# A change to a kernel

A Trainium2 kernel in raw Bass. Each change is traced through the code before it is run; then its result is given, and at the end why.

## The inputs

From the reference program:

~~~python
kernel_name = 'mk_decoder_postln_d1_seqx_r4_e58c83'
~~~

The reference program's inputs, by name, type and shape:

~~~text
x: float32 [4, 512, 512]
ctx_2048: float32 [4, 1601, 512]
mask_BxS2_bk0: bool [4, 1601]
L0_attn_Wq: float32 [512, 512]
L0_attn_Wk: float32 [512, 512]
L0_attn_Wv: float32 [512, 512]
L0_attn_Wo: float32 [512, 512]
L0_ffn_gate_w: float32 [16, 512]
L0_ffn_expert_bias: float32 [16]
L0_ffn_w_gate: float32 [16, 256, 512]
L0_ffn_w_up: float32 [16, 256, 512]
L0_ffn_w_down: float32 [16, 512, 256]
L0_ffn_sw_gate: float32 [256, 512]
L0_ffn_sw_up: float32 [256, 512]
L0_ffn_sw_down: float32 [512, 256]
~~~

## The kernel

This version passes the check below. Parts that the changes do not touch are left out, as marked.

~~~python
from contextlib import ExitStack
import numpy as np
import concourse.bass as bass
from concourse import mybir
F32 = mybir.dt.float32
F32R = mybir.dt.float32r
BF16 = mybir.dt.bfloat16
U8 = mybir.dt.uint8
U32 = mybir.dt.uint32
I32 = mybir.dt.int32
ALU = mybir.AluOpType
ACT = mybir.ActivationFunctionType
AX = mybir.AxisListType.X
P = 128
B, T, D = 4, 512, 512
NH, HD = 16, 32
M = 1601
E, I, TOPK = 16, 256, 4
EPS = 1e-5
MASKED = -1e30
TT = T // P
NT = B * TT
DC = D // P
IC = I // P
HG = NH * HD // P
# ... lines 26 to 28 left out
MQ = 402
MP = 4 * MQ
MC = -(-M // P)
ML = MP - (MC - 1) * P
MR = M - (MC - 1) * P
# ... lines 34 to 37 left out
def self_attention(nc, sem, rows, xT, x, wqkvT, woT, rope, gather_x1):
    with ExitStack() as ctx:
        def sb(name, shape, dt=F32):
            return ctx.enter_context(nc.sbuf_tensor(name, shape, dt))
# ... lines 42 to 77 left out
        scored, maxed, max_hi, max_lo = sem("scored"), sem("maxed"), sem("max_hi"), sem("max_lo")
# ... lines 79 to 83 left out
        NG = B * HG
        assert HG == TT
# ... lines 86 to 88 left out
        def weight_load(n):
# ... lines 90 to 92 left out
            assert (slot, n) == (1, DC) and HG * GW + HG * D <= 3 * HG * GW
# ... lines 94 to 101 left out
        def groups(body, finish):
            def run(eng):
                for hg in range(HG):
                    body(0, hg, hg == 0, False)
                with eng.Fori(1, B - 1) as b:
                    for hg in range(HG):
                        body(b, hg, False, False)
                for hg in range(HG):
                    body(B - 1, hg, False, hg == HG - 1)
                finish()
            return run
        with nc.Block() as block:
            @block.sync
            def _(sp):
# ... lines 116 to 127 left out
                with sp.Fori(1, B) as b:
# ... lines 129 to 131 left out
            def _(pool):
# ... lines 133 to 141 left out
                nc.gpsimd.affine_select(out=mask_qk[:, :], in_=mask_qk[:, :], compare_op=ALU.is_ge, fill=MASKED,
                                        base=0, pattern=[[-1, P]], channel_multiplier=1).then_inc(const_pool, 1)
                nc.gpsimd.affine_select(out=mask_kq[:, :], in_=mask_kq[:, :], compare_op=ALU.is_ge, fill=MASKED,
                                        base=0, pattern=[[1, P]], channel_multiplier=-1).then_inc(const_pool, 1)
                def lo_x(b):
                    pool.wait_ge(x_hi, b + 1)
                    nc.gpsimd.tensor_tensor(x_sp[:, 1, :, :], x_raw[:, :, :], x_sp[:, 0, :, :].bitcast(F32),
                                            ALU.subtract).then_inc(x_lo, 1)
                def lo_q(g):
                    pool.wait_ge(q_hi, g + 1)
                    src, _, hi, lo = split_places(0)
                    nc.gpsimd.tensor_tensor(lo, src, hi.bitcast(F32), ALU.subtract).then_inc(q_lo, 1)
                def lo_out(g, hg):
                    pool.wait_ge(o_hi, g + 1)
                    nc.gpsimd.tensor_tensor(o_sp[:, 1, hg, :], o_f[:, :], o_sp[:, 0, hg, :].bitcast(F32),
                                            ALU.subtract).then_inc(o_lo, 1)
                def group(b, hg, first, last):
# ... lines 159 to 163 left out
                    if hg == HG - 2 and not (isinstance(b, int) and b == B - 1):
# ... lines 165 to 167 left out
                groups(group, lambda: lo_out(NG - 1, HG - 1))(pool)
            @block.scalar
            def _(act):
# ... lines 171 to 189 left out
                def group(b, hg, first, last):
# ... lines 191 to 215 left out
                    if hg == HG - 2 and not (isinstance(b, int) and b == B - 1):
# ... lines 217 to 225 left out
                groups(group, lambda: hi_out(NG - 1, HG - 1))(act)
            @block.vector
            def _(dve):
# ... lines 229 to 232 left out
                for n in range(W_LOADS):
                    dve.wait_ge(w_hi, n + 1)
                    _, place, hi, lo = weight_load(n)
                    nc.vector.tensor_tensor(lo, place, hi.bitcast(F32), ALU.subtract).then_inc(w_lo, 1)
                def rotate(g):
# ... lines 238 to 240 left out
                    for s in range(2):
                        part = slice(s * QK // 2, (s + 1) * QK // 2)
                        nc.vector.tensor_tensor(qk_cos[:, s, :, :], proj_ps[:, :, part], cos_t[:, :, :],
                                                ALU.mult).then_inc(roped, 1)
                        swapped = proj_ps[:, :, part].rearrange("p t (n two) -> p t n two", two=2)[:, :, :, ::-1]
                        nc.vector.tensor_tensor(qk_sin[:, s, :, :].rearrange("p t (n two) -> p t n two", two=2),
                                                swapped, sin_t[:, :, :].rearrange("p t (n two) -> p t n two", two=2),
                                                ALU.mult).then_inc(roped, 1)
# ... lines 249 to 256 left out
                    nc.vector.tensor_tensor(lo, src, hi.bitcast(F32), ALU.subtract).then_inc(k_lo, 1)
# ... lines 258 to 272 left out
                def finish_out(g):
                    dve.wait_ge(den_inv, g * 3 + 3)
                    nc.vector.tensor_tensor(o_f[:, :], o_ps[:, :], o_f[:, :], ALU.mult).then_inc(o_scaled, 1)
# ... lines 276 to 283 left out
                def group(b, hg, first, last):
# ... lines 285 to 290 left out
                    for qt in range(TT):
                        for h in range(GH):
                            n = qt * GH + h
                            dve.wait_ge(scored, g * GH * TT + n + 1)
# ... lines 295 to 305 left out
                    nc.vector.tensor_scalar(neg_max[:, :, :, 0], row_max[:, :, :], -1.0, None,
                                            ALU.mult).then_inc(max_hi, 1)
                    dve.wait_ge(max_hi, g + 1)
                    nc.vector.scalar_tensor_tensor(neg_max[:, :, :, 1], row_max[:, :, :], -1.0,
                                                   neg_max[:, :, :, 0].bitcast(F32), ALU.mult, ALU.subtract
# ... lines 311 to 319 left out
                def finish():
                    for part in range(3):
                        invert_sums(NG - 1, part)
                    finish_out(NG - 1)
                    add_residual(B - 1)
# ... lines 325 to 329 left out
            def _(pe):
# ... lines 331 to 350 left out
                def scores(g, qt, half):
                    w = (qt + 1) * P
                    for h in range(2 * half, 2 * half + 2):
                        n = qt * GH + h
                        if qt == 0:
                            pe.wait_ge(q_stacked, g * GH + h + 1)
                            pe.wait_ge(k_stacked, g * GH + h + 1)
                        if n >= 2:
                            pe.wait_ge(maxed, g * GH * TT + n - 1)
                        else:
                            pe.wait_ge(exped, g * GH * TT)
                        wide = max(w, 2 * P)
                        nc.tensor.matmul(score_ps[:, n % 2, 0:wide], q_st[0:3 * HD, h, qt * P:w],
                                         k_st[0:3 * HD, h, 0:wide], start=True, stop=False)
                        nc.tensor.matmul(score_ps[:, n % 2, w - P:w], ident_b[:, :], mask_qk[:, :],
                                         start=False, stop=True).then_inc(scored, 1)
# ... lines 367 to 392 left out
                def group(b, hg, first, last):
# ... lines 394 to 411 left out
                    for n in range(2 * TT):
                        scores(g, n // 2, n % 2)
# ... lines 414 to 447 left out
                groups(group, lambda: project_out(B - 1))(pe)
def layer_norm(nc, sem, ctx, rows, name, by_scalar=False):
# ... lines 450 to 455 left out
    rooted, inverted, normed = sem(name + "_rooted"), sem(name + "_inverted"), sem(name + "_normed")
# ... lines 457 to 459 left out
    def aggregate(dve, b):
        if b == 0:
            nc.vector.memset(eps[:, :], EPS).then_inc(eps_set, 1)
        for t in range(b * TT, b * TT + TT):
            dve.wait_ge(gathered, t + 1)
            nc.vector.bn_aggr(mean_var[:, t, :], stats[:, t, :]).then_inc(aggregated, 1)
    def root(act, b):
        mine = slice(b * TT, b * TT + TT)
        act.wait_ge(eps_set, 1)
        act.wait_ge(aggregated, b * TT + TT)
        nc.scalar.activation(rstd[:, mine], mean_var[:, mine, 1], ACT.Sqrt, bias=eps[:, 0:1]).then_inc(rooted, 1)
    def normalise(dve, b):
        mine = slice(b * TT, b * TT + TT)
        dve.wait_ge(aggregated, b * TT + TT)
        nc.vector.tensor_scalar(half_v[:, mine], mean_var[:, mine, 1], EPS, -0.5, ALU.add, ALU.mult
                                ).then_inc(inverted, 1)
        dve.wait_ge(rooted, b + 1)
        nc.vector.reciprocal(rstd[:, mine], rstd[:, mine]).then_inc(inverted, 1)
        for n in range(2):
            dve.wait_ge(inverted, b * 5 + 2 + n)
            nc.vector.tensor_tensor(half_v[:, mine], half_v[:, mine], rstd[:, mine], ALU.mult).then_inc(inverted, 1)
        dve.wait_ge(inverted, b * 5 + 4)
        nc.vector.scalar_tensor_tensor(rstd[:, mine], half_v[:, mine], 1.5, rstd[:, mine], ALU.add, ALU.mult
                                       ).then_inc(inverted, 1)
        dve.wait_ge(inverted, b * 5 + 5)
        if by_scalar:
            nc.vector.scalar_tensor_tensor(half_v[:, mine], mean_var[:, mine, 0], -1.0, rstd[:, mine],
                                           ALU.mult, ALU.mult).then_inc(shifted, 1)
            return
        for t in range(b * TT, b * TT + TT):
            nc.vector.tensor_scalar(rows[:, t, :], rows[:, t, :], mean_var[:, t, 0:1], rstd[:, t:t + 1],
                                    ALU.subtract, ALU.mult).then_inc(normed, 1)
    def root_and_scale(act, b):
        root(act, b)
        act.wait_ge(shifted, b + 1)
        for t in range(b * TT, b * TT + TT):
            nc.scalar.activation(rows[:, t, :], rows[:, t, :], ACT.Identity, bias=half_v[:, t:t + 1],
                                 scale=rstd[:, t:t + 1]).then_inc(normed, 1)
    return gather, aggregate, root_and_scale if by_scalar else root, normalise, normed
def cross_attention(nc, sem, rows, x1_norm, ctxT, ctx_rows, mask, gather_x2):
    with ExitStack() as ctx:
        def sb(name, shape, dt=F32):
            return ctx.enter_context(nc.sbuf_tensor(name, shape, dt))
        _, aggregate, root, normalise, normed = x1_norm
        RING = 3
        raw = sb("raw", [P, RING, M])
        ct = sb("ct", [P, 2, DC, MP], F32R)
        cr = sb("cr", [P, 2, MC, D], F32R)
        x1_t = sb("x1_t", [P, 2, DC, T], F32R)
        mask_u8 = sb("mask_u8", [1, MP], U8)
        mask_bias = sb("mask_bias", [1, 2, MP], BF16)
        any_kept = sb("any_kept", [1, 1])
        weigh = sb("weigh", [P, MP])
# ... lines 513 to 521 left out
        raw_in = [sem(f"c_raw_in{slot}") for slot in range(RING)]
        mask_in = sem("c_mask_in")
        consts, zeroed = sem("c_consts"), sem("c_zeroed")
        raw_hi = sem("c_raw_hi")
        raw_lo_v, raw_lo_p = sem("c_raw_lo_v"), sem("c_raw_lo_p")
        bias_set, any_found, kept_done = sem("c_bias_set"), sem("c_any_found"), sem("c_kept_done")
        scored, maxed, exped, inverted = sem("c_scored"), sem("c_maxed"), sem("c_exped"), sem("c_inverted")
        turned, hi_done, lo_done = sem("c_turned"), sem("c_hi_done"), sem("c_lo_done")
        read_out, written = sem("c_read_out"), sem("c_written")
        SCALE = float(D) ** -0.5
        GR = M // D
        row_groups = [(c, min(c + GR, MC - 1)) for c in range(0, MC - 1, GR)] + [(MC - 1, MC)]
        LOADS = DC + len(row_groups)
# ... lines 535 to 541 stand in the diff
            if t + TT < NT:
                turns.append(("x", t + TT))
        place_in_turns = {what: k for k, what in enumerate(turns)}
        def places(n):
            if n < DC:
                return raw[:, n % RING, 0:M], ct[:, 0, n, 0:M], ct[:, 1, n, 0:M]
            c0, c1 = row_groups[n - DC]
            k = P if c1 < MC else MR
            return (raw[0:k, n % RING, 0:(c1 - c0) * D],
                    *(cr[0:k, part, c0:c1, :].rearrange("p c d -> p (c d)") for part in range(2)))
# ... lines 552 to 562 stand in the diff
                cols = slice(what[1] % TT * P, (what[1] % TT + 1) * P)
                return bank.rearrange("p (c q) -> p c q", c=DC), *(x1_t[:, part, :, cols] for part in range(2))
            c0, c1 = TG[what[2]]
            k = P if c1 < MC else ML
            return (bank[0:k, 0:(c1 - c0) * P],
                    *(weigh_t[0:k, part, c0:c1, :].rearrange("p c q -> p (c q)") for part in range(2)))
        with nc.Block() as block:
            @block.sync
            def _(sp):
                def load(b, n):
                    dst = places(n)[0]
                    if n < DC:
                        sp.dma_start(dst, ctxT[b, :, n, :]).then_inc(raw_in[n % RING], 16)
                    elif n < LOADS - 1:
                        c0, c1 = row_groups[n - DC]
                        sp.dma_start(dst.rearrange("p (c d) -> p c d", d=D),
                                     ctx_rows[b, c0 * P:c1 * P, :].rearrange("(c p) d -> p c d", p=P)
# ... lines 580 to 607 stand in the diff
                        nc.gpsimd.tensor_tensor(lo, src, hi.bitcast(F32), ALU.subtract).then_inc(raw_lo_p, 1)
            @block.scalar
            def _(act):
                def hi_context(b, n):
                    act.wait_ge(raw_in[n % RING], loaded(b, n))
                    if n < DC:
                        act.wait_ge(scored, b * TT)
                    else:
                        act.wait_ge(read_out, b * TT)
                    src, hi, _ = places(n)
                    nc.scalar.activation(hi, src, ACT.Copy).then_inc(raw_hi, 1)
                def hi_turned(what):
                    act.wait_ge(turned, place_in_turns[what] + 1)
                    if what[0] == "w":
                        act.wait_ge(read_out, what[1])
                    elif what[1] >= TT:
                        act.wait_ge(scored, what[1] - TT + 1)
                    src, hi, _ = turned_place(what)
                    nc.scalar.activation(hi, src, ACT.Copy).then_inc(hi_done, 1)
                def exponentials(n):
                    qt = n % TT
                    act.wait_ge(maxed, n * 2 + 2)
                    if n >= 1:
                        act.wait_ge(turned, place_in_turns["w", n - 1, NG - 1] + 1)
# ... lines 632 to 634 left out
                def tile(n):
                    b, qt = n // TT, n % TT
                    if qt == 0:
                        hi_context(b, DC)
                        hi_context(b, DC + 1)
                    hi_turned(("w", n, 0))
                    hi_turned(("w", n, 1))
                    if qt == 0:
                        hi_context(b, DC + 2)
                    hi_turned(("w", n, 2))
                    if qt == 0:
                        hi_context(b, DC + 3)
                    hi_turned(("w", n, 3))
                    if qt == 0:
                        hi_context(b, DC + 4)
                    if n + TT < NT:
                        hi_turned(("x", n + TT))
                    if qt == TT - 2 and b + 1 < B:
                        hi_context(b + 1, 0)
                    if n + 1 < NT:
                        exponentials(n + 1)
# ... lines 656 to 669 stand in the diff
            @block.vector
            def _(dve):
                def lo_context(b, n):
                    src, hi, lo = places(n)
                    dve.wait_ge(raw_hi, b * LOADS + n + 1)
                    nc.vector.tensor_tensor(lo, src, hi.bitcast(F32), ALU.subtract).then_inc(raw_lo_v, 1)
                def lo_turned(what):
                    dve.wait_ge(hi_done, place_in_turns[what] + 1)
                    src, hi, lo = turned_place(what)
# ... lines 679 to 693 stand in the diff
                    if qt == 0:
                        nc.vector.tensor_copy(kept[:, :], score_ps[:, 0, MQ:MQ + 1]).then_inc(kept_done, 1)
                    nc.vector.tensor_reduce(stat[:, qt % 2, 0:1], score_ps[:, :, 0:MQ],
                                            mybir.AxisListType.XY, ALU.max).then_inc(maxed, 1)
                    dve.wait_ge(maxed, n * 2 + 1)
                    nc.vector.tensor_scalar(stat[:, qt % 2, 1:2], stat[:, qt % 2, 0:1], 0.1 * MASKED, -SCALE,
                                            ALU.max, ALU.mult).then_inc(maxed, 1)
                def invert(n):
# ... lines 702 to 709 left out
                    nc.vector.tensor_tensor(stat[:, qt % 2, 3:4], stat[:, qt % 2, 3:4], kept[:, :],
                                            ALU.mult).then_inc(inverted, 1)
                def write(n):
# ... lines 713 to 715 left out
                    nc.vector.scalar_tensor_tensor(row, out_ps[:, n % 2, :], stat[:, n % 2, 3:4], row,
                                                   ALU.mult, ALU.add).then_inc(written, 1)
                    dve.wait_ge(written, n + 1)
                    gather_x2(n)
                def tile(n):
# ... lines 721 to 724 left out
                    if qt == 0:
                        lo_context(b, DC)
                        lo_context(b, DC + 1)
                    lo_turned(("w", n, 0))
                    lo_turned(("w", n, 1))
                    if qt == 0:
                        lo_context(b, DC + 2)
                    lo_turned(("w", n, 2))
                    if qt == 0:
                        lo_context(b, DC + 3)
                    lo_turned(("w", n, 3))
                    if n + 1 < NT:
                        maximum(n + 1)
                    if qt == 0:
                        lo_context(b, DC + 4)
                    if n + TT < NT:
# ... lines 741 to 768 stand in the diff
                write(NT - 1)
            @block.tensor
            def _(pe):
                def turn(what):
                    k = place_in_turns[what]
                    if k >= 2:
# ... lines 775 to 781 stand in the diff
                    else:
                        c0, c1 = TG[what[2]]
                        pe.wait_ge(exped, what[1] + 1)
                        for c in range(c0, c1):
                            rest = P if c < MC - 1 else ML
                            mm = nc.tensor.transpose(turn_ps[0:rest, k % 2, (c - c0) * P:(c - c0 + 1) * P],
                                                     weigh[:, c * P:c * P + rest], ident[:, :])
                    mm.then_inc(turned, 1)
                def scores(n, behind):
                    b, qt = n // TT, n % TT
                    pe.wait_ge(exped, n)
                    pe.wait_ge(lo_done, place_in_turns["x", n] + 1)
                    if qt == 0:
                        pe.wait_ge(any_found, b + 1)
                        pe.wait_ge(bias_set, b + 1)
                        nc.tensor.matmul(score_ps[:, 0, MQ:MQ + 1], ones_f[:, :], any_kept[:, :], start=True,
                                         stop=True)
                    if qt == 1:
                        pe.wait_ge(kept_done, b + 1)
                    for f in range(4):
                        nc.tensor.matmul(score_ps[:, f, 0:MQ], ones_b[:, :], mask_bias[:, b % 2, f * MQ:(f + 1) * MQ],
                                         start=True, stop=False)
                    for c in range(DC):
                        if qt == 0:
                            pe.wait_ge(*split(b, c))
                        for xs, cs in PASSES:
                            for f in range(4):
                                mm = nc.tensor.matmul(score_ps[:, f, 0:MQ], x1_t[:, xs, c, qt * P:(qt + 1) * P],
                                                      ct[:, cs, c, f * MQ:(f + 1) * MQ], start=False,
                                                      stop=(c == DC - 1 and (xs, cs) == PASSES[-1]))
                        if c == DC - 1:
                            mm.then_inc(scored, 1)
                        for what in behind[c]:
                            turn(what)
                def read(n, first, last):
# ... lines 817 to 819 left out
                    for c in range(first, last):
                        k = P if c < MC - 1 else ML
                        pe.wait_ge(lo_done, place_in_turns["w", n, c // 4] + 1)
                        if qt == 0:
                            pe.wait_ge(*split(b, min(DC + c // GR, LOADS - 1)))
                        for m, (ws, cs) in enumerate(PASSES):
                            mm = nc.tensor.matmul(out_ps[:, n % 2, :], weigh_t[0:k, ws, c, :], cr[0:k, cs, c, :],
                                                  start=(c == 0 and m == 0), stop=(c == MC - 1 and m == 2))
# ... lines 828 to 836 stand in the diff
                    read(n, 0, MC)
                turn(("w", NT - 1, 0))
                turn(("w", NT - 1, 1))
                for i, (c0, c1) in enumerate(TG):
                    read(NT - 1, c0, c1)
                    if i + 2 < NG:
                        turn(("w", NT - 1, i + 2))
def route(nc, sem, rows, x2_norm, gate_wT, expert_bias, x2_rows, plan, load_shared, hi_shared):
    slot_of, weight_of, token_at, expert_at = plan
    _, x2_aggregate, x2_root, x2_normalise, x2_normed = x2_norm
    with ExitStack() as ctx:
        def sb(name, shape, dt=F32):
            return ctx.enter_context(nc.sbuf_tensor(name, shape, dt))
        MARKS = 4
        N_TILES = T * B // SLOTS
# ... lines 852 to 867 left out
        assert 2 ** 4 == E
# ... lines 869 to 891 left out
        gate_in, consts = sem("r_gate_in"), sem("r_consts")
# ... lines 893 to 895 left out
        scored, step, ranks = sem("r_scored"), sem("r_step"), sem("r_ranks")
# ... lines 897 to 900 left out
        with nc.Block() as block:
            @block.sync
            def _(sp):
                sp.wait_ge(consts, CONSTS)
# ... lines 905 to 907 left out
                for b in range(B):
# ... lines 909 to 911 left out
                sp.wait_ge(x2_out, B * 16)
            @block.gpsimd
            def _(pool):
                nc.gpsimd.memset(ident[:, :], 1.0).then_inc(consts, 1)
                nc.gpsimd.memset(earlier[:, :], 1.0).then_inc(consts, 1)
                nc.gpsimd.memset(ones_b[:, :], 1.0).then_inc(consts, 1)
                nc.gpsimd.memset(gw[:, :, :], 0.0).then_inc(consts, 1)
                for table, pattern, up in ((count, [[1, P]], 0), (steps_of, [[SLOTS, N_TILES]], 0),
                                           (token_id, [[P, NT]], 1)):
                    nc.gpsimd.iota(table[:, :], pattern=pattern, base=0, channel_multiplier=up,
                                   allow_small_or_imprecise_dtypes=True).then_inc(consts, 1)
                pool.wait_ge(consts, 7)
                nc.gpsimd.affine_select(out=ident[:, :], in_=ident[:, :], compare_op=ALU.is_equal, fill=0.0,
                                        base=0, pattern=[[-1, P]], channel_multiplier=1).then_inc(consts, 1)
                nc.gpsimd.affine_select(out=earlier[:, :], in_=earlier[:, :], compare_op=ALU.is_ge, fill=0.0,
                                        base=-1, pattern=[[1, P]], channel_multiplier=-1).then_inc(consts, 1)
            @block.scalar
            def _(act):
                for b in range(B):
# ... lines 931 to 940 left out
                for b in range(B):
                    if b + 1 < B:
# ... lines 943 to 948 left out
                    nc.scalar.activation(score[:, b * TT:(b + 1) * TT, :],
                                         score_ps[:, :].rearrange("p (t e) -> p t e", e=P)[:, :, 0:E],
                                         ACT.Sigmoid).then_inc(scored, 1)
# ... lines 952 to 961 left out
            def _(dve):
# ... lines 963 to 966 left out
                def choose():
                    dve.wait_ge(scored, B)
# ... lines 969 to 980 left out
                    dve.wait_ge(consts, CONSTS)
# ... lines 982 to 990 left out
                    assert n_step[0] == N_COUNTED
                def weigh():
                    for j in range(TOPK):
                        stepped(nc.vector.tensor_tensor(picked[:, j, :, :], hit[:, j, :, :], score[:, :, :], ALU.mult))
# ... lines 995 to 1002 left out
                    stepped(nc.vector.tensor_tensor(weight_of[:, :, :], weight_of[:, :, :],
                                                    total[:, :].unsqueeze(1).broadcast_to([P, TOPK, NT]), ALU.mult))
                def lay_out():
# ... lines 1006 to 1027 left out
                    stepped(nc.vector.scalar_tensor_tensor(place[:, :, :],
                                                           first[:, 0:E].unsqueeze(1).broadcast_to([P, NT, E]),
                                                           float(SLOTS), ranks_of, ALU.mult, ALU.add))
# ... lines 1031 to 1033 left out
                    for j in range(TOPK):
                        stepped(nc.vector.tensor_tensor(picked[:, j, :, :], hit[:, j, :, :], place[:, :, :], ALU.mult))
# ... lines 1036 to 1055 left out
                for b in range(B):
# ... lines 1057 to 1059 left out
                nc.vector.tensor_tensor(gw_sp[:, 1, :, :], gw[:, :, :], gw_sp[:, 0, :, :].bitcast(F32),
                                        ALU.subtract).then_inc(gw_lo, 1)
                for b in range(B):
                    if b + 1 < B:
                        x2_normalise(dve, b + 1)
                    for c in range(DC):
                        dve.wait_ge(x2_hi, b * DC + c + 1)
                        nc.vector.tensor_tensor(x2_t[:, b % 2, 1, c, :], turn_ps[:, c, :],
                                                x2_t[:, b % 2, 0, c, :].bitcast(F32), ALU.subtract).then_inc(x2_lo, 1)
# ... lines 1069 to 1074 left out
            def _(pe):
                def turn(b, c):
                    if c == 0:
                        pe.wait_ge(x2_normed, b * TT + TT)
                    if b >= 1:
                        pe.wait_ge(x2_lo, (b - 1) * DC + c + 1)
                    for t in range(TT):
                        mm = nc.tensor.transpose(turn_ps[:, c, t * P:(t + 1) * P],
                                                 rows[:, b * TT + t, c * P:(c + 1) * P], ident[:, :])
                    mm.then_inc(turned, 1)
# ... lines 1085 to 1093 left out
                def turn_scores(b):
                    pe.wait_ge(logits_out, b + 1)
                    if b >= 1:
                        pe.wait_ge(scored, b)
# ... lines 1098 to 1120 left out
                pe.wait_ge(consts, CONSTS)
                for c in range(DC):
                    turn(0, c)
                pe.wait_ge(gw_lo, 1)
                for b in range(B):
                    for c in range(DC):
                        logit(b, c)
                        if b + 1 < B:
                            turn(b + 1, c)
# ... lines 1130 to 1133 left out
def routed_experts(nc, sem, w_experts, x2_rows, y_rows, plan, lo_shared):
    _, _, token_at, expert_at = plan
    with ExitStack() as ctx:
        def sb(name, shape, dt=F32):
            return ctx.enter_context(nc.sbuf_tensor(name, shape, dt))
        HALVES = SLOTS // P
        GATE, UP, DOWN = range(3)
        PART = WE // 3
        assert PART == DC * I == IC * D
        w_raw = sb("e_w_raw", [P, 2, 3, PART])
        w_sp = sb("e_w_sp", [P, 2, 3, 2, PART], F32R)
        index = sb("e_index", [P, 2, HALVES], U32)
# ... lines 1146 to 1156 left out
        consts = sem("e_consts")
# ... lines 1158 to 1182 left out
        with nc.Block() as block:
            @block.sync
            def _(sp):
                def load(m, par, part, expert):
                    if past(m, 2):
                        sp.wait_ge(w_lo[part], m - 1)
                        sp.wait_ge(consts, 2)
                    sp.dma_start(w_raw[:, par, part, :],
                                 w_experts[bass.ds(expert, 1), :, part * PART:(part + 1) * PART]
                                 .rearrange("o p n -> p (o n)")).then_inc(w_in[part][par], 16)
# ... lines 1193 to 1195 left out
                def step(n, par):
                    if exists(n + 3):
                        expert = which(n + 3)
                        load(n + 3, 1 - par, GATE, expert)
                        load(n + 3, 1 - par, UP, expert)
                    if exists(n + 2):
                        load(n + 2, par, DOWN, which(n + 2))
                    if exists(n):
                        sp.wait_ge(y_first, n + 1)
                        sp.wait_ge(y_second, n + 1)
                        sp.wait_ge(consts, 2)
# ... lines 1207 to 1209 left out
                sp.wait_ge(consts, 2)
# ... lines 1211 to 1214 left out
            def _(pool):
                nc.gpsimd.memset(ident[:, :], 1.0).then_inc(consts, 1)
                pool.wait_ge(consts, 1)
                nc.gpsimd.affine_select(out=ident[:, :], in_=ident[:, :], compare_op=ALU.is_equal, fill=0.0,
                                        base=0, pattern=[[-1, P]], channel_multiplier=1).then_inc(consts, 1)
                def step(n, par):
                    m, par = n + 3, 1 - par
                    if exists(m):
                        ready = m + 1 if isinstance(m, int) else pool.to_reg(m + 1)
                        pool.wait_ge(consts, 2)
                        pool.wait_ge(indexed, ready)
                        for half in range(HALVES):
                            nc.gpsimd.indirect_dma_start(
                                x_g[:, par, half, :], None, x2_rows,
                                bass.IndirectOffsetOnAxis(ap=index[:, par, half:half + 1], axis=0)
# ... lines 1230 to 1273 left out
            def _(dve):
                def lo_w(m, par, part):
                    dve.wait_ge(w_hi[part], m + 1)
                    nc.vector.tensor_tensor(w_sp[:, par, part, 1, :], w_raw[:, par, part, :],
                                            w_sp[:, par, part, 0, :].bitcast(F32), ALU.subtract
                                            ).then_inc(w_lo[part], 1)
                def step(n, par):
                    if exists(n + 3):
# ... lines 1282 to 1286 left out
                        nc.vector.tensor_scalar(index[:, 1 - par, :], token_at[:, bass.ds(m * HALVES, HALVES)],
                                                1.0, None, ALU.mult).then_inc(indexed, 1)
                    if isinstance(n, int) and n == -AHEAD:
                        lo_shared(dve)
                    if exists(n + 2):
                        lo_w(n + 2, par, GATE)
                        lo_w(n + 2, par, UP)
                        for i in range(2):
                            dve.wait_ge(x_hi, (n + 2) * 2 + i + 1)
                            some = slice(i * DC // 2, (i + 1) * DC // 2)
                            nc.vector.tensor_tensor(x_t[:, par, 1, some, :], turn_ps[:, i, :, :],
                                                    x_t[:, par, 0, some, :].bitcast(F32), ALU.subtract
                                                    ).then_inc(x_lo, 1)
                    if exists(n + 1):
# ... lines 1301 to 1306 left out
                        nc.vector.tensor_tensor(h_f[:, 1 - par, :, :], up_ps[:, 1 - par, :, :], gated[:, 1 - par, :, :],
                                                ALU.mult).then_inc(h_done, 1)
                        dve.wait_ge(h_hi, m + 1)
                        nc.vector.tensor_tensor(h_sp[:, 1 - par, 1, :, :], h_f[:, 1 - par, :, :],
                                                h_sp[:, 1 - par, 0, :, :].bitcast(F32), ALU.subtract
                                                ).then_inc(h_lo, 1)
                    if exists(n):
# ... lines 1314 to 1316 left out
                        nc.vector.tensor_scalar(y[:, par, 1, :], down_ps[:, 1, :], 1.0, None, ALU.mult
# ... lines 1318 to 1320 left out
            def _(pe):
# ... lines 1322 to 1335 left out
                def turn(m, par):
                    for half in range(HALVES):
                        pe.wait_ge(x_in[half][par], times(m, par) * 8)
                    for c in range(DC):
                        i = c // (DC // 2)
                        if c % (DC // 2) == 0 and past(m, 1):
                            pe.wait_ge(x_lo, (m - 1) * 2 + i + 1)
                        for half in range(HALVES):
                            mm = nc.tensor.transpose(turn_ps[:, i, c % (DC // 2), half * P:(half + 1) * P],
                                                     x_g[:, par, half, c * P:(c + 1) * P], ident[:, :])
                        if c % (DC // 2) == DC // 2 - 1:
                            mm.then_inc(x_turned, 1)
# ... lines 1348 to 1360 left out
                def step(n, par):
                    if exists(n + 1):
                        front(n + 1, 1 - par, GATE)
                    if exists(n + 2):
                        turn(n + 2, par)
# ... lines 1366 to 1369 left out
                pe.wait_ge(consts, 2)
                steps(step, pe)
def combine(nc, sem, rows, w_sp, y_rows, plan, out):
    slot_of, weight_of, _, _ = plan
    with ExitStack() as ctx:
        def sb(name, shape, dt=F32):
            return ctx.enter_context(nc.sbuf_tensor(name, shape, dt))
        gather, aggregate, root, normalise, normed = layer_norm(nc, sem, ctx, rows, "norm3", by_scalar=True)
        RING = 4
        PART = WE // 3
        assert PART == DC * I == IC * D
        y_g = sb("y_g", [P, RING, TOPK, D])
# ... lines 1382 to 1390 left out
        consts = sem("s_consts")
# ... lines 1392 to 1395 left out
        y_in = [sem(f"y_in{slot}") for slot in range(RING)]
        added, stored = sem("y_added"), sem("f_stored")
        with nc.Block() as block:
            @block.sync
            def _(sp):
                for b in range(B):
                    sp.wait_ge(normed, (b + 1) * TT)
                    sp.dma_start(out[b].rearrange("(t p) d -> p t d", p=P), rows[:, b * TT:(b + 1) * TT, :]
                                 ).then_inc(stored, 16)
                sp.wait_ge(stored, B * 16)
            @block.gpsimd
            def _(pool):
                nc.gpsimd.memset(ident[:, :], 1.0).then_inc(consts, 1)
                pool.wait_ge(consts, 1)
                nc.gpsimd.affine_select(out=ident[:, :], in_=ident[:, :], compare_op=ALU.is_equal, fill=0.0,
                                        base=0, pattern=[[-1, P]], channel_multiplier=1).then_inc(consts, 1)
                for t in range(NT):
                    for j in range(TOPK):
                        if t >= RING:
                            u = t - RING
                            pool.wait_ge(added, (u - u % 2) * TOPK + 2 * j + u % 2 + 1)
                        nc.gpsimd.indirect_dma_start(
                            y_g[:, t % RING, j, :], None, y_rows,
                            bass.IndirectOffsetOnAxis(ap=slot_of[:, j, t:t + 1], axis=0)
                        ).then_inc(y_in[t % RING], 16)
            @block.scalar
            def _(act):
# ... lines 1423 to 1441 left out
                root(act, 0)
# ... lines 1443 to 1445 left out
                root(act, 1)
                root(act, 2)
                root(act, 3)
            @block.vector
            def _(dve):
                def lo_x2(b, c):
                    dve.wait_ge(x2_hi, b * DC + c + 1)
                    nc.vector.tensor_tensor(x2_t[:, 1, c, b * T:(b + 1) * T], turn_ps[:, c % 2, :],
                                            x2_t[:, 0, c, b * T:(b + 1) * T].bitcast(F32), ALU.subtract
                                            ).then_inc(x2_lo, 1)
                def front(b):
# ... lines 1457 to 1460 left out
                    nc.vector.tensor_tensor(h_f[:, :, :], up_ps[:, :, :], gated[:, :, :], ALU.mult).then_inc(h_done, 1)
                    dve.wait_ge(h_hi, b + 1)
                    nc.vector.tensor_tensor(h_sp[:, b % 2, 1, :, :], h_f[:, :, :],
                                            h_sp[:, b % 2, 0, :, :].bitcast(F32), ALU.subtract).then_inc(h_lo, 1)
                def add_routed(first, last, behind_shared=False):
                    for pair in range(first, last, 2):
                        for j in range(TOPK):
                            for t in (pair, pair + 1):
                                if j == 0:
                                    dve.wait_ge(y_in[t % RING], 16 * TOPK * (t // RING + 1))
# ... lines 1471 to 1474 left out
                                nc.vector.scalar_tensor_tensor(rows[:, t, :], y_g[:, t % RING, j, :],
                                                               weight_of[:, j, t:t + 1], rows[:, t, :],
                                                               ALU.mult, ALU.add).then_inc(added, 1)
# ... lines 1478 to 1486 left out
                def norm(b):
# ... lines 1488 to 1491 left out
                    aggregate(dve, b)
                    normalise(dve, b)
# ... lines 1494 to 1517 left out
            def _(pe):
                def turn(b, c):
                    n = b * DC + c
                    if n >= 2:
                        pe.wait_ge(x2_lo, n - 1)
                    for t in range(TT):
                        mm = nc.tensor.transpose(turn_ps[:, c % 2, t * P:(t + 1) * P],
                                                 rows[:, b * TT + t, c * P:(c + 1) * P], ident[:, :])
                    mm.then_inc(turned, 1)
                def front(b):
                    pe.wait_ge(x2_lo, b * DC + DC)
                    for part, ps, start_at, free, done in ((0, gate_ps, 0, silu_done, gate_done),
                                                           (1, up_ps, PART, h_done, up_done)):
                        if b == 0 and part == 1:
                            for c in range(DC):
                                turn(1, c)
# ... lines 1534 to 1559 left out
                pe.wait_ge(consts, 2)
# ... lines 1561 to 1570 left out
def experts(nc, sem, rows, x2_norm, w_experts, gate_wT, expert_bias, out):
    with ExitStack() as ctx:
# ... lines 1573 to 1585 left out
        def lo_shared(dve):
            dve.wait_ge(shared_hi, 1)
            nc.vector.tensor_tensor(shared_sp[:, 1, :], shared_raw[:, :], shared_sp[:, 0, :].bitcast(F32),
                                    ALU.subtract).then_inc(shared_lo, 1)
# ... lines 1590 to 1594 left out
def decoder_block(nc, xT, x, ctxT, ctx_rows, mask, wqkvT, woT, rope, w_experts, gate_wT, expert_bias, out):
    with ExitStack() as ctx:
        def sem(name):
            return ctx.enter_context(nc.semaphore(name))
        rows = ctx.enter_context(nc.sbuf_tensor("rows", [P, NT, D], F32))
# ... lines 1600 to 1602 left out
        cross_attention(nc, sem, rows, x1_norm, ctxT, ctx_rows, mask, x2_norm[0])
# ... lines 1604 to 1644 left out
~~~

## The check

Each version is built for the chip and then run in the instruction-level simulator with its race detector on. The run must end, and the outputs must be finite and agree with the reference within bounds. A version can fail by a data race, a semaphore race, a deadlock, NaN or inf, wrong values, a read of memory that it has not written, or a refusal by the build. The simulator fills memory that was never written with NaN and refuses most reads of bytes that still belong to an earlier tile. The race detector takes semaphore waits and drains, with what follows from them, as order. Queue order serves between TensorE's matmuls and transposes, except in the row-tile case below; on another engine it does not order a compute instruction's write after an earlier compute instruction's read, whatever the distance. It also counts as data races, when nothing orders them, two engines on one PSUM bank and 32-partition quadrant, reads included; two matmuls from different row tiles of one tiling mode into one bank and quadrant; and two Pool instructions in which different Q7 cores both read or both write the same 16 partitions, the cores being counted from each operand's start partition. A wait on an engine's compute instruction covers its earlier compute instructions. Most reads of SBUF or PSUM bytes last written under another tensor's name are refused, padding included.

## Change 1, to the kernel above

~~~diff
--- before.py
+++ after.py
@@ -535,7 +535,8 @@
         POOL_LOADS = (1, 3)
         TG = [(c, min(c + 4, MC)) for c in range(0, MC, 4)]
         NG = len(TG)
-        assert LOADS % RING == 0 and NG == 4 and LOADS == DC + 5
+        assert LOADS % RING == 0 and NG == 4 and LOADS == DC + 5 and TT == DC
+        LATE_NORMS = {1: 2, TT + 1: 3}
         turns = [("x", t) for t in range(TT)]
         for t in range(NT):
             turns += [("w", t, i) for i in range(NG)]
@@ -552,11 +553,15 @@
         def loaded(b, n):
             return b * (16 * LOADS // RING) + 16 * (n // RING + 1)
         def split(b, n):
-            n, behind = n % LOADS, n // LOADS
-            if n in POOL_LOADS:
-                return raw_lo_p, (b + behind) * len(POOL_LOADS) + POOL_LOADS.index(n) + 1
+            b, n = b + n // LOADS, n % LOADS
+            if by_pool(b, n):
+                return raw_lo_p, (b - 1) * len(POOL_LOADS) + POOL_LOADS.index(n) + 1
+            if b == 0:
+                return raw_lo_v, n + 1
             mine = [m for m in range(LOADS) if m not in POOL_LOADS]
-            return raw_lo_v, (b + behind) * len(mine) + mine.index(n) + 1
+            return raw_lo_v, LOADS + (b - 1) * len(mine) + mine.index(n) + 1
+        def by_pool(b, n):
+            return b >= 1 and n in POOL_LOADS
         def turned_place(what):
             bank = turn_ps[:, place_in_turns[what] % 2, :]
             if what[0] == "x":
@@ -580,28 +585,38 @@
                                      ).then_inc(raw_in[n % RING], 16)
                     else:
                         sp.dma_start(dst, ctx_rows[b, (MC - 1) * P:M, :]).then_inc(raw_in[n % RING], 16)
-                for b in range(B):
+                load(0, 0)
+                sp.wait_ge(consts, 4)
+                sp.dma_start(mask_u8[:, 0:M], mask[0]).then_inc(mask_in, 16)
+                for n in range(1, LOADS):
+                    if n >= RING:
+                        sp.wait_ge(*split(0, n - RING))
+                    load(0, n)
+                for b in range(1, B):
+                    sp.wait_ge(bias_set, b)
+                    sp.wait_ge(any_found, b)
+                    sp.dma_start(mask_u8[:, 0:M], mask[b]).then_inc(mask_in, 16)
                     for n in range(LOADS):
-                        if b >= 1 or n >= RING:
-                            sp.wait_ge(*split(b, n - RING))
+                        sp.wait_ge(*split(b, n - RING))
                         load(b, n)
-                        if n == RING - 1:
-                            if b == 0:
-                                sp.wait_ge(consts, 5)
-                            else:
-                                sp.wait_ge(bias_set, b)
-                                sp.wait_ge(any_found, b)
-                            sp.dma_start(mask_u8[:, 0:M], mask[b]).then_inc(mask_in, 16)
             @block.gpsimd
             def _(pool):
+                nc.gpsimd.memset(mask_u8[:, M // 4 * 4:MP], 0).then_inc(consts, 1)
                 nc.gpsimd.memset(ident[:, :], 1.0).then_inc(consts, 1)
                 nc.gpsimd.memset(ones_b[:, :], 1.0).then_inc(consts, 1)
                 nc.gpsimd.memset(ones_f[:, :], 1.0).then_inc(consts, 1)
-                nc.gpsimd.memset(mask_u8[:, :], 0).then_inc(consts, 1)
                 pool.wait_ge(consts, 4)
                 nc.gpsimd.affine_select(out=ident[:, :], in_=ident[:, :], compare_op=ALU.is_equal, fill=0.0,
                                         base=0, pattern=[[-1, P]], channel_multiplier=1).then_inc(consts, 1)
-                for b in range(B):
+                def set_bias(b):
+                    pool.wait_ge(mask_in, b * 16 + 16)
+                    if b >= 2:
+                        pool.wait_ge(scored, (b - 1) * TT)
+                    nc.gpsimd.tensor_scalar(mask_bias[:, b % 2, :], mask_u8[:, :], 1.0, -MASKED, ALU.subtract,
+                                            ALU.mult).then_inc(bias_set, 1)
+                set_bias(0)
+                for b in range(1, B):
+                    set_bias(b)
                     for n in POOL_LOADS:
                         pool.wait_ge(raw_hi, b * LOADS + n + 1)
                         src, hi, lo = places(n)
@@ -656,14 +671,15 @@
                     if qt == TT - 2 and b + 1 < B:
                         for c in range(1, DC):
                             hi_context(b + 1, c)
+                root(act, 0)
                 act.wait_ge(zeroed, 4)
-                for b in range(B):
+                hi_context(0, 0)
+                for c in range(1, DC):
+                    hi_turned(("x", c - 1))
+                    hi_context(0, c)
+                hi_turned(("x", TT - 1))
+                for b in range(1, B):
                     root(act, b)
-                hi_context(0, 0)
-                for t in range(TT):
-                    hi_turned(("x", t))
-                for c in range(1, DC):
-                    hi_context(0, c)
                 exponentials(0)
                 for n in range(NT):
                     tile(n)
@@ -679,15 +695,11 @@
                     nc.vector.tensor_tensor(lo, src, hi.bitcast(F32), ALU.subtract).then_inc(lo_done, 1)
                 def find_any(b):
                     dve.wait_ge(mask_in, b * 16 + 16)
-                    if b >= 1:
+                    if b == 0:
+                        dve.wait_ge(consts, 5)
+                    else:
                         dve.wait_ge(scored, (b - 1) * TT + 1)
                     nc.vector.tensor_reduce(any_kept[:, :], mask_u8[:, :], AX, ALU.max).then_inc(any_found, 1)
-                def set_bias(b):
-                    dve.wait_ge(mask_in, b * 16 + 16)
-                    if b >= 2:
-                        dve.wait_ge(scored, (b - 1) * TT)
-                    nc.vector.tensor_scalar(mask_bias[:, b % 2, :], mask_u8[:, :], 1.0, -MASKED, ALU.subtract,
-                                            ALU.mult).then_inc(bias_set, 1)
                 def maximum(n):
                     qt = n % TT
                     dve.wait_ge(scored, n + 1)
@@ -741,28 +753,30 @@
                         lo_turned(("x", n + TT))
                     if qt == TT - 3 and b + 1 < B:
                         find_any(b + 1)
-                        set_bias(b + 1)
                     if qt == TT - 2 and b + 1 < B:
                         for c in range(DC):
-                            if c not in POOL_LOADS:
+                            if not by_pool(b + 1, c):
                                 lo_context(b + 1, c)
-                for b in range(B):
-                    aggregate(dve, b)
+                    if n in LATE_NORMS:
+                        normalise(dve, LATE_NORMS[n])
+                aggregate(dve, 0)
                 for part in range(2):
                     nc.vector.memset(ct[:, part, :, M:MP].bitcast(F32), 0.0).then_inc(zeroed, 1)
                     nc.vector.memset(cr[:, part, MC - 1, :].bitcast(F32), 0.0).then_inc(zeroed, 1)
+                find_any(0)
+                dve.wait_ge(zeroed, 4)
                 normalise(dve, 0)
-                dve.wait_ge(zeroed, 4)
                 lo_context(0, 0)
-                for t in range(TT):
-                    lo_turned(("x", t))
-                find_any(0)
-                set_bias(0)
-                for c in range(1, DC):
-                    if c not in POOL_LOADS:
-                        lo_context(0, c)
+                lo_turned(("x", 0))
+                lo_context(0, 1)
+                lo_turned(("x", 1))
+                lo_context(0, 2)
+                lo_turned(("x", 2))
+                lo_context(0, 3)
+                lo_turned(("x", 3))
                 for b in range(1, B):
-                    normalise(dve, b)
+                    aggregate(dve, b)
+                normalise(dve, 1)
                 maximum(0)
                 for n in range(NT):
                     tile(n)
@@ -775,7 +789,7 @@
                         pe.wait_ge(lo_done, k - 1)
                     if what[0] == "x":
                         t = what[1]
-                        pe.wait_ge(normed, (t // TT + 1) * TT)
+                        pe.wait_ge(normed, t + 1)
                         for c in range(DC):
                             mm = nc.tensor.transpose(turn_ps[:, k % 2, c * P:(c + 1) * P],
                                                      rows[:, t, c * P:(c + 1) * P], ident[:, :])
@@ -828,9 +842,9 @@
                     if last == MC:
                         mm.then_inc(read_out, 1)
                 pe.wait_ge(consts, 5)
-                for t in range(TT):
-                    turn(("x", t))
-                scores(0, ((), (), (), ()))
+                turn(("x", 0))
+                turn(("x", 1))
+                scores(0, ((("x", 2),), (("x", 3),), (), ()))
                 for n in range(NT - 1):
                     scores(n + 1, ((("w", n, 0), ("w", n, 1)), (("w", n, 2),), (("w", n, 3),),
                                    (("x", n + TT),) if n + TT < NT else ()))
~~~

### Trace

1. Hunks in order.
- `LATE_NORMS = {1: 2, TT + 1: 3}` and a wider assert.
- `split` and `by_pool`: batch 0's low parts all count on `raw_lo_v`; Pool takes loads 1 and 3 from batch 1 on.
- SP: the mask DMA moves before the batch's loads; batch 0's waits `consts` 4.
- Pool: a short `mask_u8` memset comes first; `set_bias` moves here; its loop starts at 1.
- ACT: `root(act, 0)` first, then `hi_context` and `hi_turned` interleaved, then the other roots.
- DVE: `find_any` waits `consts` 5; `set_bias` removed; aggregates and norms spread out.
- PE: `normed` wait becomes `t + 1`; turns x2 and x3 move behind `scores(0)`.

2. Constants. M=1601, MP=1608, MC=13, GR=3, so there are 5 row groups and LOADS=9. TT=DC=4, so the assert holds. `mine` is [0,2,4,5,6,7,8].

3. Do the counts in `split` match the DVE's increments? In batch 0 the DVE runs `lo_context` 0,1,2,3 in the prologue and 4..8 in tile 0, giving `raw_lo_v` 1..9, and `return raw_lo_v, n + 1` agrees. In batch 1 it runs 0 and 2 in tile 2, then 4..8 in tile 4, giving 10..16; split(1,0)=9+0+0+1=10 and split(1,8)=16. Pool's split(1,1)=1, split(1,3)=2, split(3,3)=6. The tuple assignment uses the old `n`: split(1,-3) gives b=0, n=6, value 7. All agree.

4. Are all bytes of `mask_u8` written before they are read? The memset covers 1600..1607 and the DMA 0..1600, together 0..1607. They overlap at byte 1600. SP waits `consts` 4; the fifth increment's instruction stands behind `pool.wait_ge(consts, 4)`, so 4 means exactly the four memsets, the mask one included. `find_any(0)` waits `mask_in` 16 and `consts` 5. Pool's `set_bias(0)` waits `mask_in` 16, whose DMA followed the memset. No byte is left unwritten or unordered.

5. Is `set_bias` legal on Pool? Its operands are `mask_u8` and `mask_bias`, both SBUF, partition 0, u8 in and bf16 out; the Trainium skill (GPSIMD Engine Reference) bars PSUM, and neither is there. The arithmetic is unchanged: (0-1)·1e30 and 0.

6. Is `mask_bias` overwritten while PE reads it? Batch b reuses the half of b-2, whose last score is tile (b-1)·4-1. `pool.wait_ge(scored, (b - 1) * TT)` means those tiles are finished: for b=2, `scored` 4. For b=1 the half is fresh. PE waits `bias_set` b+1 before reading at qt 0.

7. Can the next mask DMA overwrite bytes still being read, or mix increments? `sp.wait_ge(bias_set, b)` and `sp.wait_ge(any_found, b)` mean both readers of mask b-1 finished, each after its own `mask_in` wait. One mask DMA is in flight at a time, as the DMA page's advice on one semaphore per in-flight slot requires.

8. Does moving the mask DMA to the head of the batch make a cycle? Mask 1 follows load(0,8), which waits split(0,5)=6, incremented in DVE tile 0. `find_any(1)` stands in tile 1, later. Mask 2 follows load(1,8), which waits split(1,5)=9+3+1=13, incremented in tile 4; `any_found` 2 comes from tile 1 and `bias_set` 2 from Pool. `find_any(2)` is in tile 5. Mask 3 follows load(2,8), tile 8; `find_any(3)` is in tile 9. Pool's `set_bias(2)` before its batch-2 loads needs `scored` 4 and mask 2, both available then. Batch 2's own loads are issued after that mask anyway.

9. Prologue by hand.
- DVE: aggregate 0, memsets, find_any, normalise(0), lo 0, x0, lo 1, x1, lo 2, x2, lo 3, x3.
- ACT: root 0, hi 0, x0, hi 1, x1, hi 2, x2, hi 3, x3.
- PE: turn x0, x1, bias matmuls, c=0 passes, turn x2, c=1, turn x3, c=2, c=3.

PE c=0 needs `raw_lo_v` 1 and `lo_done` 1, both early on DVE. ACT's hi x2 needs `turned` 3, which follows c=0 only. Turn x2 has k=2, waits `lo_done` 1 and `normed` 3. c=1 needs `raw_lo_v` 2; DVE reaches it before x2. Turn x3 waits `lo_done` 2. c=2 needs 3, before DVE's lo x2. c=3 needs 4; DVE's lo 3 comes after lo x2, already freed by turn x2. ACT's hi 3 uses raw slot 0, and load(0,3) waits split(0,0)=1. No loop forms.

10. Does the turn sequence still match `place_in_turns`? It is x0,x1,x2,x3, then w(0,0); ACT and DVE follow the same order, so `turned`, `hi_done` and `lo_done` line up. Turns x2 and x3 write `turn_ps`, while the open score accumulation is in `score_ps`; they are separate PSUM tensors, and the passing kernel already places `behind` turns between score passes. Writes of x1_t columns 128..511 do not touch columns 0..127 that `scores(0)` reads; `scores(1)` waits `lo_done` 2.

11. Are the `ct` pads seen by PE? ACT waits `zeroed` 4 before `hi_context(0, 0)`, and PE's `raw_lo_v` 1 covers the DVE's earlier memsets.

12. Late norms. ACT's roots 1..3 wait `aggregated` 8, 12, 16. DVE runs all three aggregates after lo x3, before `normalise(1)`, which waits `rooted` 2. Could `root` be the scaling form that waits `shifted`? The line that builds x1_norm is left out, but the old ACT ran all roots before `hi_context(0, 0)` while DVE waited for that copy before `normalise(1)`; the scaling form would already have hung, so it is the plain root. `inverted` counts by b·5 and DVE runs 0,1,2,3 in order.

13. Is each row normalised before its turn? x4..x7 follow `normalise(1)`. x8 is turned in PE iteration n=4, waiting `normed` 9, and `normalise(2)` is at the end of DVE tile 1. x12 is in iteration 8 and `normalise(3)` in tile 5. DVE tile 1 does not itself depend on x8, nor tile 5 on x12. `rstd`, `half_v` and `mean_var` slices are distinct per batch.

14. Does `normed >= t + 1` suffice? One DVE increment per row in order, each attached to the row's own `tensor_scalar`; the turn reads only `rows[:, t, :]`. The later in-place `write(n)` depends on PE's read of tile n; its exact wait lines are left out and unchanged, but PE's output comes behind `lo_done` of x n, which stands behind that `normed` value. The row is thus complete and already read.

15. Loads 1 and 3 of batch 0 on DVE: the operands have the same shape as load 0's, and `dve.wait_ge(raw_hi, b * LOADS + n + 1)` orders them. Raw slot reuse waits the matching `raw_lo_v`. Pool's later writes to `ct` follow `raw_hi`, which follows ACT's `scored` wait.

16. Weighing: counts, slots and orders agree everywhere traced, and no cycle was found. The riskiest new access is Pool's read of `mask_u8` and write of `mask_bias` across engines; `pool.wait_ge(mask_in, b * 16 + 16)` with SP's `bias_set` wait closes the read, and `pool.wait_ge(scored, (b - 1) * TT)` with PE's `bias_set` wait closes the write. Some risk remains in the left-out lines. The forecast is that the version should pass.

Verdict before the run: it passes the check (chance of passing: 88 in 100).

### Result

The version passed the check. It also gave the right result on a Trainium2 chip.

## Why change 1 passed

A near version failed with a data race:

~~~text
RaceCondition: Single-core race (core 0)
WRITE(mask_u8) without proper synchronization with prior op WRITE(mask_u8) which is Pool instruction #54, but this WRITE is only synchronized with Pool instructions through #50. The current op is SDMA packets on HWDGE queue of SP (qSPDynamicHW) engines 0 (#13 on engine 0).
The two writes touch different bytes of one aligned 4-byte SBUF block, which the hardware read-modify-writes as a unit.
Prior Instruction I-5756 :  PL Memset out=[dt.uint8@mask_u8_set+1601:[[1608, 1], [1, 7]]] mode=Const constant=0  update:S[c_consts]++1
[cut]
~~~

From that version to this one:

~~~diff
--- before.py
+++ after.py
@@ -587,4 +587,5 @@
                         sp.dma_start(dst, ctx_rows[b, (MC - 1) * P:M, :]).then_inc(raw_in[n % RING], 16)
                 load(0, 0)
+                sp.wait_ge(consts, 4)
                 sp.dma_start(mask_u8[:, 0:M], mask[0]).then_inc(mask_in, 16)
                 for n in range(1, LOADS):
@@ -601,8 +602,8 @@
             @block.gpsimd
             def _(pool):
+                nc.gpsimd.memset(mask_u8[:, M // 4 * 4:MP], 0).then_inc(consts, 1)
                 nc.gpsimd.memset(ident[:, :], 1.0).then_inc(consts, 1)
                 nc.gpsimd.memset(ones_b[:, :], 1.0).then_inc(consts, 1)
                 nc.gpsimd.memset(ones_f[:, :], 1.0).then_inc(consts, 1)
-                nc.gpsimd.memset(mask_u8[:, M:MP], 0).then_inc(consts, 1)
                 pool.wait_ge(consts, 4)
                 nc.gpsimd.affine_select(out=ident[:, :], in_=ident[:, :], compare_op=ALU.is_equal, fill=0.0,
~~~

The weakest place is the end of `mask_u8`, written by two agents. The memset of `mask_u8[:, M // 4 * 4:MP]` covers bytes 1600 to 1607, and the DMA into `mask_u8[:, 0:M]` covers 0 to 1600. `sp.wait_ge(consts, 4)` puts the DMA after the memset: the first four increments come from the four memsets, and the fifth stands behind `pool.wait_ge(consts, 4)`.

The near version had no such wait between `load(0, 0)` and the mask DMA. Its memset of `mask_u8[:, M:MP]` wrote 1601 to 1607, so no byte was shared. Its message still names the pair: Pool Memset I-5756 at offset 1601, 7 bytes, and the SP queue's DMA write. Byte 1600 and bytes 1601 to 1603 lie in one aligned block.

The deciding rule comes from the message: an aligned 4-byte SBUF block is read-modify-written as a unit, so an engine's write (here Pool's memset) and a DMA's write to its different bytes race when nothing orders them. The new wait supplies the order; the new start makes the memset cover whole blocks, which makes the order necessary for byte 1600 as well. The wait with the old start, or the new start without the wait, was not run. The kernel before the change was protected by `sp.wait_ge(consts, 5)`.

The trace in hindsight. The forecast was right. Step 4 decided it: it saw that memset and DMA "overlap at byte 1600" and closed the order with `sp.wait_ge(consts, 4)`, which covers all four memsets. Step 1's "before the batch's loads" does not hold for batch 0, whose mask DMA follows `load(0, 0)`. Step 4 argued from the shared byte alone; the 4-byte block rule, under which even the near version's disjoint writes race, is absent, though the same wait closes that too. The last step ranked `set_bias` on Pool as riskiest, while the near version broke at the memset and DMA pair. Step 12 inferred the plain `root` from the old order because the line building `x1_norm` is left out; step 14 rested partly on left-out output lines. The pass settles both doubts for this run.

To carry over. When a change moves a DMA or a memset that fill neighbouring parts of one byte tensor, check that a wait orders them whenever their ranges meet inside one aligned 4-byte SBUF block, even if no byte is shared.
